# A change to a kernel

A Trainium2 kernel in raw Bass. Each change is traced through the code before it is run; then its result is given, and at the end why.

## The inputs

From the reference program:

~~~python
kernel_name = 'mk_perceiver_d1_seqx_r4_40e0aa'
~~~

The reference program's inputs, by name, type and shape:

~~~text
x: float32 [64, 32, 512]
ctx_512: float32 [64, 257, 128]
L0_xattn_Wq: float32 [2048, 512]
L0_xattn_w_kc_q: float32 [16, 128, 384]
L0_xattn_w_kc_kv: float32 [16, 128, 128]
L0_xattn_W_qr: float32 [16, 384, 64]
L0_xattn_W_kr: float32 [16, 128, 64]
L0_xattn_Wo: float32 [512, 2048]
L0_attn_basis_q: float32 [64, 512]
L0_attn_phase_q: float32 [512, 64]
L0_attn_amp_q: float32 [512, 64]
L0_attn_basis_k: float32 [64, 512]
L0_attn_phase_k: float32 [512, 64]
L0_attn_amp_k: float32 [512, 64]
L0_attn_basis_v: float32 [64, 512]
L0_attn_phase_v: float32 [512, 64]
L0_attn_amp_v: float32 [512, 64]
L0_attn_basis_o: float32 [64, 512]
L0_attn_phase_o: float32 [512, 64]
L0_attn_amp_o: float32 [512, 64]
L0_ffn_amp_w: float32 [512, 512]
L0_ffn_amp_b: float32 [512]
L0_ffn_ph_w: float32 [512, 512]
L0_ffn_ph_b: float32 [512]
L0_ffn_ent_w: float32 [2, 512, 2048]
L0_ffn_ent_b: float32 [2, 2048]
L0_ffn_ent_pw: float32 [2, 2048, 512]
L0_ffn_ent_pb: float32 [2, 512]
L0_ffn_path_w: float32 [2, 2, 512, 512]
L0_ffn_path_b: float32 [2, 2, 512]
L0_ffn_phase: float32 [2, 2, 512]
L0_ffn_ln3_g: float32 [2, 512]
L0_ffn_ln3_b: float32 [2, 512]
L0_ffn_ln4_g: float32 [2, 512]
L0_ffn_ln4_b: float32 [2, 512]
~~~

## The kernel

This version passes the check below. Parts that the changes do not touch are left out, as marked.

~~~python
from contextlib import ExitStack
import numpy as np
import concourse.bass as bass
from concourse import mybir
ALU = mybir.AluOpType
ACT = mybir.ActivationFunctionType
F32 = mybir.dt.float32
F32R = mybir.dt.float32r
AX_X = mybir.AxisListType.X
P = 128
B, S, D = 64, 32, 512
L, DC = 257, 128
H, K = 16, 128
DQ, R = 384, 64
HARM, HD = 64, 32
FE = 2048
TILES = B * S // P
BT = P // S
# ... lines 19 to 21 left out
HG = 4
EPS = 1e-5
PI = float(np.pi)
def wait(engine, sem, value):
    if isinstance(value, int) and value <= 0:
        return
    engine.wait_ge(sem, value)
# ... lines 29 to 41 left out
def low_part(nc, low, value, high):
    return nc.vector.tensor_tensor(low, value, high.bitcast(F32), ALU.subtract)
def query_path(nc, x_s, early, w_qr, w_kr, late, angle_q, centre_q, x1, spare, crossing, ident, eps, w_vo_dram, q_dram):
    with ExitStack() as ctx:
# ... lines 46 to 48 left out
        def sem(name):
            handle = ctx.enter_context(nc.semaphore(name))
            used.append(handle.num)
            return handle
# ... lines 53 to 215 left out
        def _(dve):
# ... lines 217 to 237 left out
            def rotate(i, J, k):
# ... lines 239 to 245 left out
                nc.vector.tensor_tensor(rot[:, k % 2], weight, angles, ALU.mult).then_inc(rot_ready, 1)
            def split_rot(n, k):
                dve.wait_ge(rot_rounded, n + 1)
                wait(dve, multiplied, n - 1)
                low_part(nc, rot_parts[1][:, k % 2], rot[:, k % 2], rot_parts[0][:, k % 2]).then_inc(rot_split, 1)
# ... lines 251 to 256 left out
            def split_vo(i, J):
                dve.wait_ge(vo_rounded, 2 * i + J + 1)
                low_part(nc, w_vo[1][:, J], ps[:, VO_BANK], w_vo[0][:, J]).then_inc(vo_split, 1)
# ... lines 260 to 318 left out
        def _(pe):
# ... lines 320 to 362 left out
            def carry(i, J, sign):
# ... lines 364 to 368 left out
                if first(i) and J == 1 and sign == 0:
                    pe.wait_ge(x_split, TILES)
# ... lines 371 to 417 left out
        def _(act):
            def normalise_group(g):
                act.wait_ge(x_measured, 4 * g + 4)
                nc.scalar.activation(deviation[:], moments[:, :, 1], ACT.Sqrt, bias=eps[:]).then_inc(x_rooted, 1)
# ... lines 422 to 425 left out
            def round_x(t):
                act.wait_ge(x_turned, t + 1)
                nc.scalar.activation(x_place(x_t[0], t), flipped(t), ACT.Copy).then_inc(x_rounded, 1)
            def round_keys(i, e):
                act.wait_ge(key_ready, 4 * i + e + 1)
                wait(act, multiplied, 8 * i + e - 3)
                nc.scalar.activation(key_parts[0][:, e], turned_raw[:, e % 2], ACT.Copy).then_inc(key_rounded, 1)
            def round_wq(i, ab):
                act.wait_ge(early_loaded[ab], 16 * (i + 1))
                wait(act, projected, 8 * i - 1 + ab)
                nc.scalar.activation(wq_parts[0][:, ab], raw_early[:, ab, 0:D].rearrange("p (c k) -> p c k", c=CD), ACT.Copy).then_inc(wq_rounded, 1)
            def round_rot(n, k):
                act.wait_ge(rot_ready, n + 1)
                wait(act, multiplied, n - 1)
                nc.scalar.activation(rot_parts[0][:, k % 2], rot[:, k % 2], ACT.Copy).then_inc(rot_rounded, 1)
            def copy_p(U, ab):
                act.wait_ge(multiplied, 4 * U + 2 * ab + 1)
                wait(act, m_stored, 4 * (U - 1) + 2 * ab + 2)
                nc.scalar.activation(p_sb[:, ab], ps[:, P_BANK], ACT.Copy).then_inc(p_copied, 1)
            def store_a(U, ab, sign):
                act.wait_ge(projected, 4 * U + 2 * sign + ab + 1)
                wait(act, reduced, 4 * (U - 1) + 2 * sign + 2)
                nc.scalar.activation(q_sb[:, ab, sign], ps[:, A_BANK + ab], ACT.Copy).then_inc(a_stored, 1)
            def store_qr(U, sign):
                act.wait_ge(reduced, 4 * U + 2 * sign + 2)
                wait(act, carried, 4 * (U - 1) + 2 * sign + 2)
                nc.scalar.activation(qr_sb[:, sign].rearrange("p b s -> p s b"), ps[:, QR_BANK].rearrange("p (s b) -> p s b", s=G),
                                     ACT.Copy).then_inc(qr_stored, 1)
            def store_qc(U, J, sign):
                base = BASES[J][sign]
                for ab in range(2):
# ... lines 457 to 460 left out
                    nc.scalar.activation(staged[:, :, ab, base:base + G], ps[:, QC_BANK + ab].rearrange("p (b s) -> p b s", b=B),
                                         ACT.Copy).then_inc(qc_stored, 1)
            def store_vo(i, J):
                act.wait_ge(vo_done, 2 * i + J + 1)
                wait(act, w_vo_out[J], 32 * i)
                nc.scalar.activation(w_vo[0][:, J], ps[:, VO_BANK], ACT.Copy).then_inc(vo_rounded, 1)
# ... lines 467 to 522 left out
            act.dma_start(angle[:], angle_q).then_inc(angle_loaded, 16)
            act.dma_start(raw_qr[:, 0].rearrange("p c r -> p (c r)"), w_qr[0]).then_inc(qr_loaded[0], 16)
            act.dma_start(centre[:], centre_q).then_inc(centre_loaded, 16)
            act.dma_start(raw_early[:, 0], early[0]).then_inc(early_loaded[0], 16)
# ... lines 527 to 546 left out
HOLO = CD * 3 * HARM + D
class HoloWeights:
    def __init__(self, spare, amp_nat, phase_nat, basis_o, amp_o, phase_o):
        self.amp_nat, self.phase_nat, self.basis_o, self.amp_o, self.phase_o = amp_nat, phase_nat, basis_o, amp_o, phase_o
# ... lines 551 to 553 left out
    def load(self, sp, loaded):
        nat = HOLO - D
        sp.dma_start(self.phase[:, 0:nat], self.phase_nat.rearrange("p t i -> p (t i)")).then_inc(loaded, 16)
        sp.dma_start(self.phase[:, nat:], self.phase_o).then_inc(loaded, 16)
        sp.dma_start(self.amp[:, 0:nat], self.amp_nat.rearrange("p t i -> p (t i)")).then_inc(loaded, 16)
        sp.dma_start(self.amp[:, nat:], self.amp_o).then_inc(loaded, 16)
        sp.dma_start(self.basis_out, self.basis_o).then_inc(loaded, 16)
class Crossing:
    def __init__(self, nc, ctx, cache_t, rope_kv):
        sb = lambda n, s: ctx.enter_context(nc.sbuf_tensor(n, s, F32))
        sem = lambda n: ctx.enter_context(nc.semaphore(n))
        self.cache_t, self.rope_kv = cache_t, rope_kv
# ... lines 566 to 579 left out
    def load(self, sp, b, u):
        at = bass.ds(b, 1)
        sp.dma_start(self.raw[u], self.cache_t[at].rearrange("b d l -> d (b l)")).then_inc(self.raw_loaded[u], 16)
        half = DC // 2
        for lo, hi in ((0, half), (half, 0)):
            sp.dma_start(self.swapped[u][lo:lo + half], self.cache_t[at, hi:hi + half].rearrange("b d l -> d (b l)")).then_inc(self.raw_loaded[u], 16)
    def first_queries(self, sp, q_dram):
        for u in range(2):
            sp.dma_start(self.q[:, u, 0:(H - 2) * S], q_dram[u, :, 0:H - 2].rearrange("d h s -> d (h s)")).then_inc(self.q_loaded[u], 16)
    W_VO_GROUPS = [0, H // 2, H - 2, H]
    def output_weights(self, sp, w_vo_dram, k):
        at = slice(self.W_VO_GROUPS[k], self.W_VO_GROUPS[k + 1])
        for part in range(2):
            sp.dma_start(self.w_vo[part][:, at].bitcast(F32), w_vo_dram[part][:, at]).then_inc(self.w_vo_loaded[k], 16)
    def rotate_first(self, nc, pool, part):
        pool.wait_ge(self.table_loaded, 16)
        pool.wait_ge(self.raw_loaded[0], 48)
        nc.gpsimd.tensor_tensor(part[:, 0], self.raw[0], self.table[:, 0], ALU.mult).then_inc(self.pool_chained, 1)
        nc.gpsimd.tensor_tensor(part[:, 1], self.swapped[0], self.table[:, 1], ALU.mult).then_inc(self.pool_chained, 1)
        pool.wait_ge(self.pool_chained, 2)
        nc.gpsimd.tensor_tensor(self.keys[:], part[:, 0], part[:, 1], ALU.add).then_inc(self.rotated, 1)
    def first(self, sp):
# ... lines 602 to 608 stand in the diff
        sem = lambda n: ctx.enter_context(nc.semaphore(n))
        CH = H // HG
        STEPS = 2 * BT
        PAIRS = 2 * B
        END = L - 1
        raw_later, swapped_later = sb("c_raw_later", [P, BT - 2, L]), sb("c_swapped_later", [P, BT - 2, L])
        crossing.raw += [raw_later[:, u] for u in range(BT - 2)]
        crossing.swapped += [swapped_later[:, u] for u in range(BT - 2)]
        table, raw, swapped = crossing.table, crossing.raw, crossing.swapped
        table_loaded, raw_loaded = crossing.table_loaded, crossing.raw_loaded
        part = sb("c_part", [P, 2, L])
# ... lines 620 to 625 stand in the diff
        total = sb("c_total", [P, 2, 2])
        inverse = sb("c_inverse", [P, 2, 2])
        e = sb("c_e", [P, 2, 2, L])
        e_t = pair("c_e_t", [P, 2, 2, H * S])
        ends = sb("c_ends", [P, 2, CH])
        ends_spread = sb("c_ends_spread", [P, 2, P * CH])
        whole = sb("c_whole", [P, 2, H * S])
        mixed = pair("c_mixed", [P, 2, H, BT, S])
        w_vo, w_vo_loaded = crossing.w_vo, crossing.w_vo_loaded
        scratch = sb("c_scratch", [P, D])
        row_sum, neg_mean, squares = (sb(f"c_{n}", [P, 1]) for n in ("row_sum", "neg_mean", "squares"))
        sc_ps = ctx.enter_context(nc.psum_tensor("c_sc_ps", [P, 4, D], F32))
# ... lines 638 to 647 stand in the diff
        ends_stored, ends_back = ([sem(f"c_{n}{v}") for v in range(2)] for n in ("ends_stored", "ends_back"))
        mix_done, mix_taken, mix_rounded, mix_split = (sem(f"c_{n}") for n in ("mix_done", "mix_taken", "mix_rounded", "mix_split"))
        warmed, rooted, inverted = sem("c_warmed"), sem("c_rooted"), sem("c_inverted")
        holo_loaded, holo_stepped, holo_cosined, holo_weighed = (sem(f"c_holo_{n}") for n in ("loaded", "stepped", "cosined", "weighed"))
        out_done, out_free, centred, squared, kept = (sem(f"c_{n}") for n in ("out_done", "out_free", "centred", "squared", "kept"))
        block = ctx.enter_context(nc.Block())
        q_in = q_dram.rearrange("b d h s -> b d (h s)")
        x_tiles = x.rearrange("(t p) d -> t p d", p=P)
        staged = x1[:, TILES // 2:].rearrange("p t d -> p (t d)").rearrange("p (b x) -> p b x", b=B)
# ... lines 657 to 666 left out
        def known(i, least):
            return not isinstance(i, int) or i >= least
        @block.sync
        def _(sp):
            def spread_ends(i, u):
                b, v = BT * i + u, u % 2
                at = bass.ds(b, 1)
                wait(sp, mix_taken, b - 1)
                sp.wait_ge(ended, 2 * b + 2)
# ... lines 676 to 684 stand in the diff
                    if isinstance(b, int) and b < 2:
                        continue
                    wait(sp, scored, 2 * (b - BT) + 2)
                    sp.dma_start(q[u][:, 0:(H - 2) * S], q_in[bass.ds(b, 1), :, 0:(H - 2) * S].rearrange("b d x -> d (b x)")).then_inc(q_loaded[u], 16)
                    sp.dma_start(q[u][:, (H - 2) * S:], staged[:, bass.ds(b, 1)].rearrange("p b x -> p (b x)")).then_inc(q_loaded[u], 16)
                    if known(i, 1):
                        spread_ends(i - 1, u)
                if isinstance(i, int) and i == TILES - 1:
                    for u in range(BT):
# ... lines 694 to 702 stand in the diff
            sp.wait_ge(x_loaded, 16 * TILES)
        @block.gpsimd
        def _(pool):
            pool.sem_clear(left_counted)
            pool.wait_ge(table_loaded, 16)
            def rotate(b, u, tile_of_b):
                pool.wait_ge(raw_loaded[u], 48 * (tile_of_b + 1))
                nc.gpsimd.tensor_tensor(part[:, 0], raw[u], table[:, 0], ALU.mult).then_inc(pool_chained, 1)
# ... lines 711 to 720 stand in the diff
                if half == 0:
                    wait(pool, ends_stored[v], 32 * i + 16 * (u // 2))
                nc.gpsimd.tensor_tensor(ends[:, v, 2 * half:2 * half + 2], e[:, half, :, END], inverse[:, half], ALU.mult).then_inc(ended, 1)
            def split_mixed(b, u, w):
                pool.wait_ge(mix_rounded, b + 1)
# ... lines 726 to 731 stand in the diff
                    b = BT * i + u
# ... lines 733 to 738 stand in the diff
            split_mixed(B - 1, BT - 1, 1)
        @block.vector
        def _(dve):
            def find_peak(n, v):
                dve.wait_ge(scored, n + 1)
                wait(dve, exped, n - 1)
                nc.vector.tensor_reduce(peak[:, v], sc_ps[:, 2 * v:2 * v + 2, 0:L], AX_X, ALU.max, negate=True).then_inc(peaked, 1)
            def normalise(n, v):
# ... lines 747 to 749 left out
                dve.wait_ge(dve_chained, n + 1)
                nc.vector.tensor_tensor(e[:, v, :, 0:END], e[:, v, :, 0:END], inverse[:, v].unsqueeze(2).to_broadcast([P, 2, END]), ALU.mult).then_inc(normed, 1)
            def split_turned(n, u, half):
                dve.wait_ge(et_rounded, n + 1)
                at = slice(2 * P * half, 2 * P * (half + 1))
# ... lines 755 to 761 stand in the diff
                dve.wait_ge(ends_back[v], 32 * i + 16 * (u // 2) + 16)
                wait(dve, mix_split, b - 1)
                spread = ends_spread[:, v].rearrange("p (x c) -> p c x", c=CH)
                by_chunk = lambda a: a.rearrange("p (c x) -> p c x", c=CH)
                nc.vector.scalar_tensor_tensor(by_chunk(whole[:, v]), spread, kv_t[u][:, END:L], by_chunk(mix_ps[:]),
                                               ALU.mult, ALU.add).then_inc(mix_taken, 1)
            def add_out(t):
# ... lines 769 to 772 left out
                nc.vector.scalar_tensor_tensor(row, out_ps[:], 1.0, row, ALU.mult, ALU.add, accum_out=row_sum[:]).then_inc(out_free, 1)
                dve.wait_ge(out_free, t + 1)
                nc.vector.tensor_scalar(neg_mean[:], row_sum[:], -1.0 / D, None, ALU.mult).then_inc(centred, 1)
            def keep_moments(t):
                dve.wait_ge(squared, t + 1)
                nc.vector.tensor_copy(stat[:, 0, bass.ds(t, 1)], neg_mean[:])
                nc.vector.tensor_copy(stat[:, 1, bass.ds(t, 1)], squares[:]).then_inc(kept, 1)
            def tile(i, w):
                for j in range(STEPS):
                    n, u, half = STEPS * i + j, j // 2, j % 2
                    b = BT * i + u
                    more = not (isinstance(n, int) and n == PAIRS - 1)
                    if more:
                        find_peak(n + 1, 1 - half)
                    if half == 1 and (u or known(i, 1)):
                        add_end(i - (u == 0), (u - 1) % BT)
# ... lines 789 to 802 stand in the diff
            phase, nat = holo.phase, HOLO - D
            parts = [(phase[:, 0:nat], crossing.q[:].rearrange("p u x -> p (u x)")[:, 0:nat]), (phase[:, nat:], q_later[:, 0])]
            for angle, turns in parts:
                nc.vector.tensor_scalar(turns, angle, 1.0 / (2 * PI), MAGIC, ALU.mult, ALU.add).then_inc(holo_stepped, 1)
            dve.wait_ge(holo_stepped, 2)
            for angle, turns in parts:
                nc.vector.tensor_scalar(turns, turns, MAGIC, None, ALU.subtract).then_inc(holo_stepped, 1)
            for n, turn in enumerate((TURN_HI, TURN_LO)):
                dve.wait_ge(holo_stepped, 2 * n + 4)
                for angle, turns in parts:
                    nc.vector.scalar_tensor_tensor(angle, turns, -turn, angle, ALU.mult, ALU.add).then_inc(holo_stepped, 1)
            add_end(TILES - 1, BT - 1)
            dve.wait_ge(rooted, 1)
            nc.vector.reciprocal(stat[:, 1, 0:TILES - 2], stat[:, 1, 0:TILES - 2]).then_inc(inverted, 1)
# ... lines 817 to 819 left out
            nc.vector.tensor_tensor(holo.amp, holo.amp, holo.phase, ALU.mult).then_inc(holo_weighed, 1)
# ... lines 821 to 825 left out
        def _(act):
            def exponential(n, v):
# ... lines 828 to 830 left out
                for c in range(2):
                    last = nc.scalar.activation(e[:, v, c], sc_ps[:, 2 * v + c, 0:L], ACT.Exp, bias=peak[:, v, c:c + 1],
                                                accum_out=total[:, v, c:c + 1])
                last.then_inc(exped, 1)
            def round_turned(n, b, u, half):
                act.wait_ge(turned, n + 1)
                if half == 0:
                    wait(act, mix_done, b - 1)
# ... lines 839 to 847 stand in the diff
                    wait(act, out_done, t - 1)
                nc.scalar.activation(mixed[0][:, w, :, u], whole[:, u % 2].rearrange("p (h s) -> p h s", h=H), ACT.Copy).then_inc(mix_rounded, 1)
            def square_row(t):
                act.wait_ge(centred, t + 1)
                row = x1[:, bass.ds(t, 1)].rearrange("p t d -> p (t d)")
                if isinstance(t, int) and t == 0:
                    act.wait_ge(warmed, 1)
                nc.scalar.activation(scratch[:], row, ACT.Square, bias=neg_mean[:], accum_out=squares[:]).then_inc(squared, 1)
            def tile(i, w):
                for j in range(STEPS):
                    n, u, half = STEPS * i + j, j // 2, j % 2
                    b = BT * i + u
# ... lines 860 to 873 stand in the diff
            nc.scalar.activation(holo.phase, holo.phase, ACT.Abs).then_inc(holo_cosined, 1)
            act.wait_ge(holo_cosined, 1)
            nc.scalar.activation(holo.phase, holo.phase, ACT.Sin, bias=half_pi[:], scale=-1.0).then_inc(holo_cosined, 1)
            act.wait_ge(kept, TILES - 2)
            nc.scalar.activation(stat[:, 1, 0:TILES - 2], stat[:, 1, 0:TILES - 2], ACT.Sqrt, bias=eps[:], scale=1.0 / D).then_inc(rooted, 1)
            for t in (TILES - 2, TILES - 1):
                square_row(t)
        @block.tensor
        def _(pe):
            def score(n, b, t, u, half):
                if half == 0:
                    pe.wait_ge(q_loaded[u], queries_in(u, t))
                    pe.wait_ge(rotated_, b + 1)
                wait(pe, exped, n - 1)
                for c in range(2):
                    at = slice((2 * half + c) * P, (2 * half + c + 1) * P)
                    last = nc.tensor.matmul(sc_ps[:, 2 * half + c, 0:L], q[u][:, at], kv_t[u], start=True, stop=True)
                last.then_inc(scored, 1)
            def turn_weights(n, half):
                pe.wait_ge(normed, n + 1)
                wait(pe, et_split, n)
                for c in range(2):
# ... lines 896 to 907 stand in the diff
                wait(pe, mix_taken, b)
                for k in range(2):
                    last = multiply_parts(nc, mix_ps[:], [a[:, u, k] for a in kv], [a[:, u % 2, k] for a in e_t], k == 0, k == 1)
                last.then_inc(mix_done, 1)
            def project(t, w, heads):
# ... lines 913 to 915 left out
                for h in heads:
                    if h in crossing.W_VO_GROUPS:
                        pe.wait_ge(w_vo_loaded[crossing.W_VO_GROUPS.index(h)], 32)
# ... lines 919 to 924 left out
            def tile(i, w):
                for j in range(STEPS):
                    n, u, half = STEPS * i + j, j // 2, j % 2
                    b = BT * i + u
                    if not (isinstance(n, int) and n == PAIRS - 1):
                        ahead = (j + 1) % STEPS
# ... lines 931 to 938 stand in the diff
                        project(i - 2, w, shares[j])
                    if half == 0 and (u or known(i, 1)):
                        mix(b - 1, (u - 1) % BT)
            score(0, 0, 0, 0, 0)
            in_tiles(pe, tile)
            mix(B - 1, BT - 1)
            project(TILES - 2, 0, range(11, H))
            project(TILES - 1, 1, range(H))
# ... lines 947 to 949 left out
def self_attention(nc, x1, stat, holo, basis_t, bias, ident, eps, loads):
    with ExitStack() as ctx:
        sb = lambda n, s: ctx.enter_context(nc.sbuf_tensor(n, s, F32))
        sem = lambda n: ctx.enter_context(nc.semaphore(n))
# ... lines 954 to 1004 left out
        def _(sp):
            sp.dma_start(basis[:], basis_t).then_inc(basis_loaded, 16)
            loads.first(sp)
        @block.gpsimd
        def _(pool):
            def body(i):
                for v in range(2):
# ... lines 1012 to 1017 left out
                    nc.gpsimd.tensor_tensor(xn[:, v], row_of(t), stat[:, 0, bass.ds(t, 1)].to_broadcast([P, D]), ALU.add).then_inc(fetched, 1)
                    pool.wait_ge(fetched, t + 1)
                    nc.gpsimd.tensor_tensor(xn[:, v], xn[:, v], stat[:, 1, bass.ds(t, 1)].to_broadcast([P, D]), ALU.mult).then_inc(normed, 1)
            repeat(pool, TURNS, body)
        @block.tensor
        def _(pe):
# ... lines 1024 to 1068 left out
            def mix(t):
                for done in (e_out_a, e_out_d, z_out_a, z_out_d):
                    pe.wait_ge(done, t + 1)
                for h in range(HH):
                    half = h % 2
# ... lines 1074 to 1116 left out
        def _(dve):
# ... lines 1118 to 1125 left out
            def weigh(t, v):
                dve.wait_ge(exped, t + 1)
                nc.vector.tensor_reduce(total[:, v], e[:, v], AX_X, ALU.add).then_inc(summed, 1)
# ... lines 1129 to 1131 left out
                nc.vector.tensor_tensor(e[:, v], e[:, v], inverse[:, v].unsqueeze(2).to_broadcast([P, HH, S]), ALU.mult).then_inc(weighed, 1)
# ... lines 1133 to 1151 left out
            def add(t):
# ... lines 1153 to 1156 left out
                nc.vector.tensor_scalar(neg_mean[:], row_sum[:], -1.0 / D, None, ALU.mult).then_inc(centred, 1)
            def keep(t):
                dve.wait_ge(squared, t + 1)
                nc.vector.tensor_copy(stat[:, 0, bass.ds(t, 1)], neg_mean[:])
                nc.vector.tensor_copy(stat[:, 1, bass.ds(t, 1)], squares[:]).then_inc(kept, 1)
            dve.sem_inc(kept, 1)
            dve.wait_ge(rooted_last, 1)
            nc.vector.reciprocal(stat[:, 1, TILES - 2:], stat[:, 1, TILES - 2:]).then_inc(inverted_last, 1)
            dve.wait_ge(weights_done, 2)
            nc.vector.tensor_scalar(score_w[:].rearrange("p (t r) j -> p r t j", r=4),
                                    ps[0:HARM, 2:6, 0:4 * HARM].rearrange("p r (t j) -> p r t j", t=4),
                                    float(np.float32(1.0) / np.sqrt(np.float32(HD))), None, ALU.mult).then_inc(score_w_out, 1)
# ... lines 1169 to 1173 left out
        def _(act):
            def take_input(t):
                act.wait_ge(turned, t + 1)
                wait(act, reduced_done, t)
                nc.scalar.activation(xn_t[:], ps[:, T_BANK].rearrange("p (c x) -> p c x", c=CD), ACT.Copy).then_inc(turned_out, 1)
# ... lines 1179 to 1190 left out
            def step(t, v, new=True, mid=True, old=True, ahead=True):
                if new:
                    act.wait_ge(u_done, 2 * t + 1)
                    wait(act, scored, t)
                    nc.scalar.activation(u_sb[:, 0], ps[:, U_BANK].rearrange("p (k b s) -> p b k s", k=HG, b=BT), ACT.Copy).then_inc(u_out_a, 1)
# ... lines 1196 to 1207 left out
                if mid:
                    act.wait_ge(ro_done, 2 * t)
                    wait(act, out_done, t - 1)
                    nc.scalar.activation(ro_sb, ps[:, P_BANK, 0:P], ACT.Copy).then_inc(ro_out, 1)
                if new:
                    act.wait_ge(z_done, 2 * t + 2)
                    wait(act, ro_done, 2 * t)
                    nc.scalar.activation(z_sb[:, 8:16].rearrange("p h j -> p (h j)"), ps[:, Z_BANK + 1], ACT.Copy).then_inc(z_out_a, 1)
                if ahead:
                    take_reduced(t + 1, 1 - v)
            nc.scalar.activation(stat[:, 1, TILES - 2:], stat[:, 1, TILES - 2:], ACT.Sqrt, bias=eps[:], scale=1.0 / D).then_inc(rooted_last, 1)
            act.wait_ge(weights_done, 2)
            places = value_w[HARM:2 * HARM].rearrange("p (c cp k kp) j -> p c cp k kp j", c=2, cp=2, k=2)
            for r in range(4):
                for c in range(2):
                    nc.scalar.activation(places[:, c, r % 2, :, r // 2],
                                         ps[HARM:2 * HARM, VALUE_BANKS[r], c * 2 * HARM:(c + 1) * 2 * HARM].rearrange("p (k j) -> p k j", k=2),
                                         ACT.Copy).then_inc(value_w_out, 1)
# ... lines 1226 to 1232 left out
class FoldLoads:
    def __init__(self, nc, ctx, paths, ent_in, ent_out, path, columns):
        sb = lambda n, s: ctx.enter_context(nc.sbuf_tensor(n, s, F32))
        sem = lambda n: ctx.enter_context(nc.semaphore(n))
# ... lines 1237 to 1253 left out
def fold_weights(nc, loads, path, rows, x2, stat, eps, spare, half_pi, folded, bias, out_norm, ident, gate):
    PH = LAYERS + LAYERS * PW
    with ExitStack() as ctx:
        sb = lambda n, s: ctx.enter_context(nc.sbuf_tensor(n, s, F32))
        sem = lambda n: ctx.enter_context(nc.semaphore(n))
# ... lines 1259 to 1370 left out
        def _(dve):
# ... lines 1372 to 1376 left out
            def sum_entangled(l, ks):
                for k in ks:
# ... lines 1379 to 1383 left out
                    nc.vector.scalar_tensor_tensor(sum_, right[:, slot], at, sum_, ALU.mult, ALU.add).then_inc(accumulated, 1)
                    dve.wait_ge(accumulated, l * CF + k + 1)
            def split_matrix(j, n, m):
                dve.wait_ge(rounded, CD * n + m + 1)
                low_part(nc, folded[1][:, j, m], raw[:, j % 2, m], folded[0][:, j, m]).then_inc(split, 1)
            def finish(j, n):
                matrix = raw[:, j % 2]
                for m in range(CD):
# ... lines 1392 to 1399 left out
                    nc.vector.tensor_scalar(matrix[:, m], matrix[:, m], col[:, GAIN + j * CD + m:GAIN + j * CD + m + 1], None, ALU.mult).then_inc(gained, 1)
# ... lines 1401 to 1407 left out
            nc.vector.reciprocal(stat[:, 1], stat[:, 1]).then_inc(inverted, 1)
# ... lines 1409 to 1419 left out
            nc.vector.tensor_scalar(phases[:], phases[:], float(np.sqrt(2.0)), None, ALU.mult).then_inc(modulated, 1)
            dve.wait_ge(modulated, 1)
            for l in range(LAYERS):
                for p in range(PW):
                    at = slice(32 * p, 32 * p + 1)
                    nc.vector.tensor_tensor(acc[at, 2 * l + 1], acc[at, 2 * l + 1], phases[at, l * PW + p], ALU.mult).then_inc(rows_weighed, 1)
# ... lines 1426 to 1436 left out
class GateWeights:
    def __init__(self, nc, ctx, paths, gate_w, gate_b):
# ... lines 1439 to 1442 left out
        self.loaded, self.fetched, self.normed = (ctx.enter_context(nc.semaphore(f"e_{n}")) for n in ("loaded", "fetched", "normed"))
# ... lines 1444 to 1447 left out
    def normalise_first(self, nc, pool, x2, stat):
        for u in range(4):
            nc.gpsimd.tensor_tensor(self.tiles[:, u], x2[:, u], stat[:, 0, u:u + 1].to_broadcast([P, D]), ALU.add).then_inc(self.fetched, 1)
            pool.wait_ge(self.fetched, u + 1)
            nc.gpsimd.tensor_tensor(self.tiles[:, u], self.tiles[:, u], stat[:, 1, u:u + 1].to_broadcast([P, D]), ALU.mult).then_inc(self.normed, 1)
        pool.wait_ge(self.normed, 4)
def feed_forward(nc, x2, stat, gate, spare, folded, bias, out_norm, eps, half_pi, ident, out):
    with ExitStack() as ctx:
        sb = lambda n, s, dtype=F32: ctx.enter_context(nc.sbuf_tensor(n, s, dtype))
        pair = lambda n, s: [sb(f"{n}_{part}", s, F32R) for part in ("high", "low")]
        sem = lambda n: ctx.enter_context(nc.semaphore(n))
        G, STEPS = 4, 4
        UNITS, TURNS = G * STEPS, TILES // G
        T = G * P
# ... lines 1462 to 1494 left out
        def _(sp):
            def body(i, final=False):
# ... lines 1497 to 1502 left out
                sp.dma_start(out.rearrange("(i u p) d -> i p u d", u=G, p=P)[bass.ds(i, 1)].rearrange("i p u d -> p (i u) d"),
                             x2[:, bass.ds(G * i, G)]).then_inc(stored, 16)
# ... lines 1505 to 1507 left out
        def _(pool):
            nc.gpsimd.memset(minus_quarter[:], -PI / 4).then_inc(preset, 1)
            def normalise_tiles(i):
                for u in range(G):
                    t = G * i + u
                    wait(pool, x_turned, t - G + 1)
                    nc.gpsimd.tensor_tensor(xn[:, u], row_of(t), stat[:, 0, bass.ds(t, 1)].to_broadcast([P, D]), ALU.add).then_inc(fetched, 1)
                    pool.wait_ge(fetched, t + 1)
                    nc.gpsimd.tensor_tensor(xn[:, u], xn[:, u], stat[:, 1, bass.ds(t, 1)].to_broadcast([P, D]), ALU.mult).then_inc(normed, 1)
            def shift_rows(i):
                for u in range(G):
                    t = G * i + u
                    pool.wait_ge(fetched, t + 1)
                    nc.gpsimd.tensor_tensor(row_of(t), row_of(t), out_norm[:, 1], ALU.add).then_inc(shifted, 1)
            def body(i, final=False):
# ... lines 1523 to 1525 left out
                for u in range(G - final):
                    pool.wait_ge(y_normed, UNITS * i + MM + u + 1)
                    nc.gpsimd.tensor_tensor(y[:, u], y[:, u], out_norm[:, 0], ALU.mult).then_inc(gained, 1)
# ... lines 1529 to 1599 left out
        def _(act):
            def round_weights(which, f, raw):
                nc.scalar.activation(tile_of(weights[0][:, which], f), tile_of(raw, f), ACT.Copy).then_inc(weights_rounded, 1)
            def round_input(i, u):
# ... lines 1604 to 1606 left out
                nc.scalar.activation(tile_of(xn_t[0], u), input_ps[:, u % 2].rearrange("p (c x) -> p c x", c=CD), ACT.Copy).then_inc(x_turned_out, 1)
            def make_gates(i):
# ... lines 1609 to 1616 left out
                nc.scalar.activation(angle[:], angle[:], ACT.Sin, bias=half_pi[:], scale=-1.0).then_inc(sined, 1)
# ... lines 1618 to 1620 left out
            def round_gated(i, u):
# ... lines 1622 to 1624 left out
                nc.scalar.activation(tile_of(h_t[0], u), tile_of(angle, u), ACT.Copy).then_inc(h_rounded, 1)
            def store_turned(i, q):
# ... lines 1627 to 1629 left out
                nc.scalar.activation(tile_of(h_t[0], u), turn_ps[:, q % 2].rearrange("p (c x) -> p c x", c=CD), ACT.Copy).then_inc(y_out, 1)
            def square(i, q):
# ... lines 1632 to 1636 left out
                nc.scalar.activation(deviation[:, u:u + 1], squares[:, u:u + 1], ACT.Sqrt, bias=eps[:], scale=1.0 / D).then_inc(rooted, 1)
# ... lines 1638 to 1664 left out
        def _(dve):
            def split_weights(which, f, raw):
                dve.wait_ge(weights_rounded, CD * which + f + 1)
                low_part(nc, tile_of(weights[1][:, which], f), tile_of(raw, f), tile_of(weights[0][:, which], f)).then_inc(weights_split, 1)
            def split_input(i, u):
                dve.wait_ge(x_turned_out, G * i + u + 1)
                low_part(nc, tile_of(xn_t[1], u), input_ps[:, u % 2].rearrange("p (c x) -> p c x", c=CD), tile_of(xn_t[0], u)).then_inc(x_split, 1)
            def apply_gates(i):
                dve.wait_ge(sined, i + 1)
                for f in range(CD):
                    dve.wait_ge(sigmad, CD * i + f + 1)
                    nc.vector.scalar_tensor_tensor(angle[:, f], angle[:, f], float(np.sqrt(2.0)), sigma[:, f], ALU.mult, ALU.mult).then_inc(h_ready, 1)
            def split_gated(i, u):
                dve.wait_ge(h_rounded, G * i + u + 1)
                low_part(nc, tile_of(h_t[1], u), tile_of(angle, u), tile_of(h_t[0], u)).then_inc(h_split, 1)
            def split_turned(i, q):
                u = q % G
                dve.wait_ge(y_out, MM * i + q + 1)
                low_part(nc, tile_of(h_t[1], u), turn_ps[:, q % 2].rearrange("p (c x) -> p c x", c=CD), tile_of(h_t[0], u)).then_inc(y_split, 1)
            def take(i, q):
# ... lines 1685 to 1691 left out
                nc.vector.scalar_tensor_tensor(y[:, u], mm_ps[:, q % 4], 1.0, bias[:, j], ALU.mult, ALU.add, accum_out=total[:, u:u + 1]).then_inc(biased, 1)
                dve.wait_ge(biased, n + 1)
                nc.vector.tensor_scalar(neg_mean[:, u:u + 1], total[:, u:u + 1], -1.0 / D, None, ALU.mult).then_inc(centred, 1)
            def normalise(i, q):
# ... lines 1696 to 1699 left out
                nc.vector.tensor_scalar(y[:, u], y[:, u], neg_mean[:, u:u + 1], rstd[:, u:u + 1], ALU.add, ALU.mult).then_inc(y_normed, 1)
            def add_row(i, u):
# ... lines 1702 to 1704 left out
                nc.vector.tensor_tensor(row_of(t), row_of(t), y[:, u], ALU.add).then_inc(summed, 1)
# ... lines 1706 to 1735 left out
                if not final:
                    split_gated(i + 1, G - 1)
                normalise(i, UNITS - 1)
            repeat_to_last(dve, TURNS, body)
            add_row(TURNS - 1, G - 2)
# ... lines 1741 to 1747 stand in the diff
    ends_dram = nc.dram_tensor("end_weights", (B, P, H // HG), F32, kind="Internal").ap()
    with ExitStack() as ctx:
        sb = lambda n, s: ctx.enter_context(nc.sbuf_tensor(n, s, F32))
        ident = sb("ident", [P, P])
        stat = sb("stat", [P, 2, TILES])
        eps = sb("eps", [P, 1])
        half_pi = sb("half_pi", [P, 1])
        ready = ctx.enter_context(nc.semaphore("ident_ready"))
        with nc.Block() as block:
            @block.gpsimd
            def _(pool):
                nc.gpsimd.memset(ident[:], 0.0).then_inc(ready, 1)
                nc.gpsimd.memset(eps[:], EPS).then_inc(ready, 1)
                nc.gpsimd.memset(half_pi[:], PI / 2).then_inc(ready, 1)
                pool.wait_ge(ready, 3)
                nc.gpsimd.affine_select(out=ident[:], in_=ident[:], compare_op=ALU.not_equal, fill=1.0,
                                        base=0, pattern=[[-1, P]], channel_multiplier=1).then_inc(ready, 1)
                pool.wait_ge(ready, 4)
        x1 = sb("x1", [P, TILES, D])
        spare = sb("spare", [P, 2 * HOLO + CD * HARM])
        holo = HoloWeights(spare, amp_nat, phase_nat, basis_o, amp_o, phase_o)
        with ExitStack() as scope:
# ... lines 1770 to 1776 stand in the diff
        gate = GateWeights(nc, ctx, paths, gate_w, gate_b)
        with ExitStack() as fold_scope:
            loads = FoldLoads(nc, fold_scope, paths, ent_in, ent_out, path, columns)
            self_attention(nc, x1, stat, holo, basis_t, bias, ident, eps, loads)
            fold_weights(nc, loads, path, rows, x1, stat, eps, spare, half_pi, folded, bias, out_norm, ident, gate)
        feed_forward(nc, x1, stat, gate, spare, folded, bias, out_norm, eps, half_pi, ident, out)
def rope_tables(length, dim):
    inv = (1.0 / 10000.0 ** (np.arange(0, dim, 2, dtype=np.float32) / np.float32(dim))).astype(np.float32)
    f = np.arange(length, dtype=np.float32)[:, None] * inv[None, :]
# ... lines 1786 to 1788 left out
def kernel(**inputs):
# ... lines 1790 to 1792 left out
    sin_k, cos_k = rope_tables(L, DC)
    swap_q = (np.arange(DQ) + DQ // 2) % DQ
    sign_q = np.where(np.arange(DQ) < DQ // 2, -1.0, 1.0)
    frequency = np.repeat((1.0 / 10000.0 ** (np.arange(0, DQ, 2, dtype=np.float32) / np.float32(DQ))).astype(np.float32), 2).astype(np.float64)
    away = frequency[:, None] * (np.arange(S // 2) + 0.5)
    middle = frequency * ((S - 1) / 2)
    by_chunk = lambda a: np.stack(a).astype(np.float32).reshape(len(a), CQ, P, -1).transpose(2, 0, 1, 3)
    angle_q = by_chunk([np.cos(away), np.sin(away)])
# ... lines 1801 to 1806 stand in the diff
    late = np.concatenate([g["xattn_w_kc_kv"], g["xattn_Wo"].T.reshape(H, K, D)], axis=2)
    by_row = lambda a: a.reshape(CD, P, -1).transpose(1, 0, 2)
    three = lambda kind: by_row(np.concatenate([g[f"attn_{kind}_{n}"] for n in "qkv"], axis=1))
    column = lambda a: a.reshape(-1, P).T
    gains = [np.ones(D, np.float32), g["ffn_ln3_g"][0], g["ffn_ln4_g"][0], g["ffn_ln3_g"][1]]
    offsets = [np.zeros(D, np.float32), g["ffn_ln3_b"][0], g["ffn_ln4_b"][0], g["ffn_ln3_b"][1]]
    columns = np.concatenate([column(a) for a in (*gains, *offsets, *g["ffn_ent_b"])], axis=1)
    rows_ = np.concatenate([g["ffn_ent_pb"], g["ffn_path_b"].reshape(-1, D), g["ffn_phase"].reshape(-1, D),
                            g["ffn_ln4_g"][1:], g["ffn_ln4_b"][1:]])
# ... lines 1816 to 1821 stand in the diff
        "basis_t": by_row(np.concatenate([g[f"attn_basis_{n}"].T for n in "qvkk"], axis=1)),
        "basis_o": by_row(g["attn_basis_o"].T), "amp_o": np.tile(g["attn_amp_o"].T, (2, 1)), "phase_o": np.tile(g["attn_phase_o"].T, (2, 1)),
        "ent_in": ent(g["ffn_ent_w"].transpose(0, 2, 1)), "ent_out": ent(g["ffn_ent_pw"]),
        "path": g["ffn_path_w"].reshape(2, 2, CD, P, D).transpose(0, 3, 1, 2, 4),
        "columns": columns, "rows": rows_,
        "gate_w": np.stack([by_row(g["ffn_ph_w"]), by_row(g["ffn_amp_w"])], axis=1),
        "gate_b": np.stack([column(g["ffn_ph_b"]), column(g["ffn_amp_b"])], axis=1),
# ... lines 1829 to 1836 left out
~~~

## The check

Each version is built for the chip and then run in the instruction-level simulator with its race detector on. The run must end, and the outputs must be finite and agree with the reference within bounds. A version can fail by a data race, a semaphore race, a deadlock, NaN or inf, wrong values, a read of memory that it has not written, or a refusal by the build. The simulator fills memory that was never written with NaN and refuses most reads of bytes that still belong to an earlier tile.

## Change 1, to the kernel above

~~~diff
--- before.py
+++ after.py
@@ -602,7 +602,7 @@
         sp.dma_start(self.table[:], self.rope_kv).then_inc(self.table_loaded, 16)
         for u in range(2):
             self.load(sp, u, u)
-def cross_attention(nc, crossing, holo, x, q_dram, w_vo_dram, ends_dram, x1, stat, ident, eps, half_pi, left_counted):
+def cross_attention(nc, crossing, holo, x, cache_n, rope_n, q_dram, w_vo_dram, ends_dram, x1, spare, stat, ident, eps, half_pi, left_counted):
     with ExitStack() as ctx:
         sb = lambda n, s, dtype=F32: ctx.enter_context(nc.sbuf_tensor(n, s, dtype))
         pair = lambda n, s: [sb(f"{n}_{part}", s, F32R) for part in ("high", "low")]
@@ -620,6 +620,8 @@
         kv_later = sb("c_kv_t", [P, BT - 1, L])
         kv_t = [crossing.keys[:]] + [kv_later[:, u] for u in range(BT - 1)]
         kv = pair("c_kv", [P, BT, 2, P])
+        own = spare[:, 0:2048].rearrange("p (n k d) -> p n k d", n=8, k=2)
+        own_table, own_raw, own_part, own_kv = own[:, 0:2], [own[:, 2 + v] for v in range(2)], own[:, 4:6], [own[:, 6 + v] for v in range(2)]
         q_later = sb("c_q", [P, BT - 2, H * S])
         q = [crossing.q[:, u] for u in range(2)] + [q_later[:, u] for u in range(BT - 2)]
         peak = sb("c_peak", [P, 2, 2])
@@ -638,10 +640,11 @@
         et_ps = ctx.enter_context(nc.psum_tensor("c_et_ps", [P, D], F32))
         mix_ps = ctx.enter_context(nc.psum_tensor("c_mix_ps", [P, D], F32))
         out_ps = ctx.enter_context(nc.psum_tensor("c_out_ps", [P, D], F32))
-        kv_ps = ctx.enter_context(nc.psum_tensor("c_kv_ps", [P, D], F32))
         x_loaded = sem("c_x_loaded")
         q_loaded, rotated_, pool_chained = crossing.q_loaded, crossing.rotated, crossing.pool_chained
-        kv_turned, kv_rounded, kv_split = (sem(f"c_{n}") for n in ("kv_turned", "kv_rounded", "kv_split"))
+        own_table_loaded, own_chained, own_ready, kv_rounded, kv_split = (
+            sem(f"c_{n}") for n in ("own_table_loaded", "own_chained", "own_ready", "kv_rounded", "kv_split"))
+        own_loaded = [sem(f"c_own_loaded{v}") for v in range(2)]
         scored, peaked, exped, normed = sem("c_scored"), sem("c_peaked"), sem("c_exped"), sem("c_normed")
         turned, et_rounded, et_split, dve_chained = sem("c_turned"), sem("c_et_rounded"), sem("c_et_split"), sem("c_dve_chained")
         ended = sem("c_ended")
@@ -676,9 +679,14 @@
                 sp.dma_start(ends_dram[at].rearrange("b p c -> p (b c)"), ends[:, v]).then_inc(ends_stored[v], 16)
                 sp.wait_ge(ends_stored[v], 32 * i + 16 * (u // 2) + 16)
                 sp.dma_start(ends_spread[:, v], ends_dram[at].rearrange("b p c -> b (p c)").to_broadcast([P, P * CH])).then_inc(ends_back[v], 16)
+            def load_own(b, u):
+                sp.dma_start(own_raw[u % 2], cache_n[bass.ds(b, 1)].rearrange("b p k d -> p (b k) d")).then_inc(own_loaded[u % 2], 16)
             def tile(i, w):
                 for u in range(BT):
                     b = BT * i + u
+                    if not (isinstance(b, int) and b < 2):
+                        wait(sp, own_chained, 2 * (b - 2) + 2)
+                        load_own(b, u)
                     if known(i, 1):
                         wait(sp, rotated_, b - BT + 1)
                         crossing.load(sp, b, u)
@@ -694,9 +702,13 @@
                         sp.wait_ge(q_loaded[u], queries_in(u, i))
                 sp.dma_start(x1[:, bass.ds(i, 1)].rearrange("p t d -> p (t d)"),
                              x_tiles[bass.ds(i, 1)].rearrange("t p d -> p (t d)")).then_inc(x_loaded, 16)
+            sp.dma_start(own_table, rope_n).then_inc(own_table_loaded, 16)
+            for u in range(2):
+                load_own(u, u)
             for u in range(2, BT):
                 crossing.load(sp, u, u)
             in_tiles(sp, tile)
+            sp.wait_ge(kv_split, B)
             holo.load(sp, holo_loaded)
             for u in range(BT):
                 spread_ends(TILES - 1, u)
@@ -711,10 +723,20 @@
                 nc.gpsimd.tensor_tensor(part[:, 1], swapped[u], table[:, 1], ALU.mult).then_inc(pool_chained, 1)
                 pool.wait_ge(pool_chained, 2 * b + 2)
                 wait(pool, scored, 2 * (b - BT) + 2)
-                wait(pool, kv_turned, b - BT + 1)
                 wait(pool, mix_taken, b - BT + 1)
                 nc.gpsimd.tensor_tensor(kv_t[u], part[:, 0], part[:, 1], ALU.add).then_inc(rotated_, 1)
                 pool.wait_ge(rotated_, b + 1)
+            def rotate_own(b, u, t):
+                half = DC // 2
+                pool.wait_ge(own_loaded[u % 2], 32 * t + 16 * (u // 2) + 16)
+                wait(pool, own_ready, 2 * b)
+                nc.gpsimd.tensor_tensor(own_part[:, 0], own_raw[u % 2], own_table[:, 0], ALU.mult).then_inc(own_chained, 1)
+                nc.gpsimd.tensor_tensor(own_part[:, 1], own_raw[u % 2], own_table[:, 1], ALU.mult).then_inc(own_chained, 1)
+                pool.wait_ge(own_chained, 2 * b + 2)
+                wait(pool, kv_split, b - 1)
+                for lo, hi in ((0, half), (half, 0)):
+                    nc.gpsimd.tensor_tensor(own_kv[u % 2][:, :, lo:lo + half], own_part[:, 0, :, lo:lo + half], own_part[:, 1, :, hi:hi + half],
+                                            ALU.add).then_inc(own_ready, 1)
             def keep_ends(n, i, u, half):
                 pool.wait_ge(normed, n + 1)
                 v = u % 2
@@ -726,6 +748,9 @@
                 nc.gpsimd.tensor_tensor(mixed[1][:, w, :, u], whole[:, u % 2].rearrange("p (h s) -> p h s", h=H),
                                         mixed[0][:, w, :, u].bitcast(F32), ALU.subtract).then_inc(mix_split, 1)
             rotate(1, 1, 0)
+            pool.wait_ge(own_table_loaded, 16)
+            for u in range(2):
+                rotate_own(u, u, 0)
             def tile(i, w):
                 for j in range(STEPS):
                     n, u, half = STEPS * i + j, j // 2, j % 2
@@ -733,6 +758,8 @@
                     keep_ends(n, i, u, half)
                     if half == 0 and not (isinstance(b, int) and b + 2 >= B):
                         rotate(b + 2, (u + 2) % BT, i + (u + 2) // BT)
+                    if half == 1 and not (isinstance(b, int) and b + 2 >= B):
+                        rotate_own(b + 2, (u + 2) % BT, i + (u + 2) // BT)
                     if half == 1 and (u or known(i, 1)):
                         split_mixed(b - 1, (u - 1) % BT, w if u else 1 - w)
             in_tiles(pool, tile)
@@ -755,7 +782,7 @@
                 low_part(nc, e_t[1][:, u % 2, :, at], et_ps[:].rearrange("p (k x) -> p k x", k=2), e_t[0][:, u % 2, :, at]).then_inc(et_split, 1)
             def split_kv(b, u):
                 dve.wait_ge(kv_rounded, b + 1)
-                low_part(nc, kv[1][:, u], kv_ps[:, 0:2 * P].rearrange("p (k x) -> p k x", k=2), kv[0][:, u]).then_inc(kv_split, 1)
+                low_part(nc, kv[1][:, u], own_kv[u % 2], kv[0][:, u]).then_inc(kv_split, 1)
             def add_end(i, u):
                 b, v = BT * i + u, u % 2
                 dve.wait_ge(mix_done, b + 1)
@@ -789,14 +816,15 @@
                     if more:
                         normalise(n + 1, 1 - half)
                     split_turned(n, u, half)
-                    if half == 0:
-                        split_kv(b, u)
+                    if half == 0 and not (isinstance(b, int) and b + 1 >= B):
+                        split_kv(b + 1, (u + 1) % BT)
                     if j == 2 and known(i, 2):
                         add_out(i - 2)
                     if j == 4 and known(i, 2):
                         keep_moments(i - 2)
             find_peak(0, 0)
             normalise(0, 0)
+            split_kv(0, 0)
             in_tiles(dve, tile)
             dve.wait_ge(holo_loaded, 80)
             dve.wait_ge(scored, 2 * B)
@@ -839,9 +867,9 @@
                 nc.scalar.activation(e_t[0][:, u % 2, :, 2 * P * half:2 * P * (half + 1)], et_ps[:].rearrange("p (k x) -> p k x", k=2),
                                      ACT.Copy).then_inc(et_rounded, 1)
             def round_kv(b, u):
-                act.wait_ge(kv_turned, b + 1)
+                act.wait_ge(own_ready, 2 * b + 2)
                 wait(act, mix_done, b - BT + 1)
-                nc.scalar.activation(kv[0][:, u], kv_ps[:, 0:2 * P].rearrange("p (k x) -> p k x", k=2), ACT.Copy).then_inc(kv_rounded, 1)
+                nc.scalar.activation(kv[0][:, u], own_kv[u % 2], ACT.Copy).then_inc(kv_rounded, 1)
             def round_mixed(b, u, t, w):
                 act.wait_ge(mix_taken, b + 1)
                 if u == 0:
@@ -860,14 +888,15 @@
                     if not (isinstance(n, int) and n == PAIRS - 1):
                         exponential(n + 1, 1 - half)
                     round_turned(n, b, u, half)
-                    if half == 0:
-                        round_kv(b, u)
+                    if half == 0 and not (isinstance(b, int) and b + 1 >= B):
+                        round_kv(b + 1, (u + 1) % BT)
                     if half == 1 and (u or known(i, 1)):
                         round_mixed(b - 1, (u - 1) % BT, i if u else i - 1, w if u else 1 - w)
                     if j == 3 and known(i, 2):
                         square_row(i - 2)
             nc.scalar.activation(scratch[:, 0:1], ident[:, 0:1], ACT.Exp).then_inc(warmed, 1)
             exponential(0, 0)
+            round_kv(0, 0)
             in_tiles(act, tile)
             round_mixed(B - 1, BT - 1, TILES - 1, 1)
             act.wait_ge(holo_stepped, 8)
@@ -896,12 +925,6 @@
                     for k in range(2):
                         last = nc.tensor.transpose(et_ps[:, (2 * k + c) * P:(2 * k + c + 1) * P], e[:, half, c, k * P:(k + 1) * P], ident[:])
                 last.then_inc(turned, 1)
-            def turn_kv(b, u):
-                pe.wait_ge(rotated_, b + 1)
-                wait(pe, kv_split, b)
-                for k in range(2):
-                    last = nc.tensor.transpose(kv_ps[:, k * P:(k + 1) * P], kv_t[u][:, k * P:(k + 1) * P], ident[:])
-                last.then_inc(kv_turned, 1)
             def mix(b, u):
                 pe.wait_ge(et_split, 2 * b + 2)
                 pe.wait_ge(kv_split, b + 1)
@@ -931,8 +954,6 @@
                         t = i + (j + 1) // STEPS
                         score(n + 1, BT * t + ahead // 2, t, ahead // 2, ahead % 2)
                     turn_weights(n, half)
-                    if half == 0:
-                        turn_kv(b, u)
                     if j >= 3 and known(i, 1):
                         project(i - 1, 1 - w, shares[j])
                     if j < 3 and known(i, 2):
@@ -1741,7 +1762,7 @@
             dve.wait_ge(y_normed, UNITS * TURNS)
             nc.vector.tensor_tensor(y[:, G - 1], y[:, G - 1], out_norm[:, 0], ALU.mult).then_inc(gained, 1)
             add_row(TURNS - 1, G - 1)
-def perceiver_block(nc, x, x_s, cache_t, early, w_qr, w_kr, late, angle_q, centre_q, rope_kv, amp_nat, phase_nat, basis_t, basis_o, amp_o, phase_o,
+def perceiver_block(nc, x, x_s, cache_t, cache_n, rope_n, early, w_qr, w_kr, late, angle_q, centre_q, rope_kv, amp_nat, phase_nat, basis_t, basis_o, amp_o, phase_o,
                     ent_in, ent_out, path, columns, rows, gate_w, gate_b, out):
     q_dram = nc.dram_tensor("carried_queries", (B, DC, H, S), F32, kind="Internal").ap()
     w_vo_dram = [nc.dram_tensor(f"output_weights_{part}", (P, H, D), F32, kind="Internal").ap() for part in ("high", "low")]
@@ -1770,7 +1791,7 @@
             crossing = Crossing(nc, scope, cache_t, rope_kv)
             used = query_path(nc, x_s, early, w_qr, w_kr, late, angle_q, centre_q, x1, spare, crossing, ident, eps, w_vo_dram, q_dram)
             left_counted = range(min(used), max(used) + 1)
-            cross_attention(nc, crossing, holo, x, q_dram, w_vo_dram, ends_dram, x1, stat, ident, eps, half_pi, left_counted)
+            cross_attention(nc, crossing, holo, x, cache_n, rope_n, q_dram, w_vo_dram, ends_dram, x1, spare, stat, ident, eps, half_pi, left_counted)
         folded = [ctx.enter_context(nc.sbuf_tensor(f"folded_{part}", [P, 4, CD, D], F32R)) for part in ("high", "low")]
         bias, out_norm = sb("bias", [P, 4, D]), sb("out_norm", [P, 2, D])
         paths = sb("paths", [P, PW, CD, D])
@@ -1801,6 +1822,7 @@
     centre_q = by_chunk([np.cos(middle), sign_q * np.sin(middle), -np.sin(middle), sign_q * np.cos(middle)])[..., 0]
     sign_k = np.where(np.arange(DC) < DC // 2, np.float32(-1), np.float32(1))
     rope_kv = np.stack([cos_k.T, (sin_k * sign_k).T], axis=1)
+    by_key = lambda a: a[:, :L - 1].reshape(len(a), 2, P, DC).transpose(0, 2, 1, 3)
     rows = lambda a, c: a.reshape(H, c, P, -1).transpose(0, 2, 1, 3).reshape(H, P, -1)
     keys_q = g["xattn_w_kc_q"].transpose(0, 2, 1)
     early = np.concatenate([rows(g["xattn_Wq"].reshape(H, K, D).transpose(0, 2, 1), CD), rows(keys_q, CQ), rows(keys_q[:, swap_q], CQ)], axis=2)
@@ -1816,6 +1838,7 @@
     ent = lambda a: a.reshape(2, CF, P, D).transpose(0, 2, 1, 3)
     arrays = {
         "x": g["x"].reshape(B * S, D), "x_s": g["x"].transpose(1, 0, 2).reshape(B * S, D), "cache_t": g["ctx_512"].transpose(0, 2, 1),
+        "cache_n": by_key(g["ctx_512"]), "rope_n": by_key(np.stack([cos_k, np.roll(sin_k * sign_k, DC // 2, axis=1)])).transpose(1, 0, 2, 3),
         "early": early, "w_qr": rows(g["xattn_W_qr"], CQ), "w_kr": g["xattn_W_kr"].transpose(0, 2, 1).reshape(H // 2, P, DC), "late": late,
         "angle_q": angle_q, "centre_q": centre_q, "rope_kv": rope_kv,
         "amp_nat": three("amp"), "phase_nat": three("phase"),
~~~

### Trace

1. The hunks, in order.
   - Signature of `cross_attention`: adds `cache_n`, `rope_n`, `spare`.
   - Views: `own = spare[:, 0:2048]` split into a table (slots 0-1), raw (2, 3), part (4-5) and kv (6, 7).
   - PSUM and semaphores: `kv_ps` and `kv_turned` go; `own_table_loaded`, `own_chained`, `own_ready`, `own_loaded[2]` come.
   - SP: `load_own`, a table load, two early loads, and `sp.wait_ge(kv_split, B)` before `holo.load`.
   - Pool: the `kv_turned` wait goes; `rotate_own` comes, in the prologue for b = 0, 1 and in the loop for b+2.
   - DVE and ACT: `split_kv` and `round_kv` read `own_kv[u % 2]`, run one batch ahead, with a prologue call for b = 0.
   - PE: `turn_kv` and its call go.
   - Host: `by_key`, `cache_n`, `rope_n`; two new parameters and the new call.

2. Do the views fit? `HOLO = CD * 3 * HARM + D`. The pattern `"p (c k) -> p c k", c=CD` on D columns and `reshape(CD, P, -1)` give CD = 4, so HOLO = 768 + 512 = 1280 and spare has 2560 + 256 = 2816 columns. 2048 = 8·2·128 fits. Each raw or kv slot is [128, 2, 128]; table and part are [128, 2, 2, 128]. No SBUF is added, and one PSUM tensor disappears.

3. Host layout. `cache_t` is `ctx_512` transposed to b, d, l, so `ctx_512` is [64, 257, 128]. `by_key` takes 256 keys to [64, 2, 128, 128], then [b, p, k, d], with key = k·128 + p. The removed transpose put `kv_t[u][:, k * P:(k + 1) * P]` into rows p of half k: the same key order. `rope_n` goes [2, 257, 128] to [2, p, k, d] to [p, 2, k, d], matching `own_table`. `load_own` flattens `p (b k) d` with b of size 1, giving [128, 2, 128], equal to its destination. The argument order `cache_t, cache_n, rope_n, early` agrees between parameters and dictionary; the code that binds them is left out.

4. Does the rotation agree with the score keys? The old form gives raw[d]·cos[d] + raw[d±64]·ss[d], with ss = sin·sign. The new second part is raw[d]·rolled[d], and `np.roll(..., DC // 2)` gives rolled[d] = ss[d±64]. For lo = 0 the add reads part1 at 64..127: raw[d+64]·ss[(d+128) mod 128] = raw[d+64]·ss[d]. For lo = 64 it reads part1 at 0..63, symmetrically. The values agree. Column 256 is still handled by `kv_t[u][:, END:L]` in `add_end`.

5. Are the operands legal? `rotate_own` touches only SBUF, so GpSimd, which cannot reach PSUM, is never handed a PSUM operand. `round_kv` copies F32 [128, 2, 128] into an F32R tile. `low_part` has two SBUF inputs, both starting at partition 0, so the quadrant hazard that the Trainium skill describes under VectorE does not arise.

6. Load counts, BT = 4. Batch b = 4t+u is load number 2t + u//2 + 1 of its parity. The wait is `32 * t + 16 * (u // 2) + 16`: b = 0 gives 16, b = 2 gives 32, b = 4 (t = 1) gives 48, b = 63 (t = 15, u = 3) gives 512 = 32 loads. In the loop the call passes `i + (u + 2) // BT`, so at u = 2 the tile number rises as it should. Can two loads of one parity share the count in flight? `wait(sp, own_chained, 2 * (b - 2) + 2)` holds load b until both multiplies of b-2 completed, and those waited for load b-2. This is the full-count-per-slot discipline the Trainium skill asks for on DMA semaphores, and it also protects `own_raw` from overwrite.

7. `own_part` and `own_kv`. Batch c first waits `own_ready >= 2c`, so both adds of c-1 are complete before part is rewritten. The Trainium skill warns that consecutive Pool instructions are no barrier; `pool.wait_ge(own_chained, 2 * b + 2)` stands between multiplies and adds. For kv slot c % 2 the last user is c-2; `wait(pool, kv_split, b - 1)` with b = c means c-1 splits, batches 0..c-2. Each split waited for `kv_rounded`, so ACT has also read it. c = 0 and 1 skip, with nothing earlier in the slot. The two adds write disjoint halves, and ACT waits for 2b+2, which the next batch cannot reach early since it waits for that value itself.

8. `kv[0]` and `kv[1]` slots. `round_kv(b)` waits `mix_done >= b - 3`: at b = 4, 1, so batch 0 is mixed before slot 0 is rewritten. `split_kv` follows through `kv_rounded`. PE's `mix` still waits `kv_split >= b + 1`. Prologue 0 plus b+1 for b = 0..62 gives 64 rounds and splits, in order. That needs a static last tile, the same requirement as `n == PAIRS - 1`; `in_tiles` itself is left out.

9. The removed `kv_turned` wait protected `kv_t[u]` from rewrite while PE transposed it. Remaining readers are `score` and `add_end`, covered by `scored >= 2 * (b - BT) + 2` and `mix_taken >= b - BT + 1`. PE's `rotated_` wait remains in `score`. Nothing printed waits on `kv_turned` any longer.

10. Does spare get overwritten by `holo.load`? SP now waits `kv_split >= 64`. The chain is own load, multiplies, `own_ready`, `kv_rounded`, `kv_split`; after the 64th split no reader or writer of the own views remains, the table included. Earlier in the block, holo's views are used only after `holo_loaded`. `query_path` used spare before; its end is left out, but SP already begins this block with unguarded loads into freshly allocated tensors.

11. Is there a cycle? First trips: SP issues the table and both raw loads without waiting, and Pool produces `own_ready` 4 after `rotate(1, 1, 0)`. Load 2 needs `own_chained` 2, from the prologue. ACT's `round_kv(0, 0)` needs `own_ready` 2, and DVE's `split_kv(0, 0)` follows.
    Middle, b = 20: ACT and DVE at half 0 want batch 21. Pool rotates it at batch 19 half 1, after `keep_ends(19)` (normed, already made), `rotate(21)` and `split_mixed(17)`. `rotate(21)` needs `mix_taken` 18, from `add_end(17)` in DVE's batch 18, which needs the ends that SP returns in its iteration 21. That iteration opens with `load_own(21)`, needing batch 19's multiplies, done by Pool at batch 17 half 1. Those need load 19 and `kv_split` 18, the latter from DVE batch 16. Every edge leads to an earlier batch.
    The split at batch 19 needs `kv_split` 20, for batches up to 19, from DVE batch 18: earlier again. Last: at b = 61 Pool rotates 63; at 62 and 63 it stops, and ACT and DVE stop after 63.

12. Semaphore clear at Pool's start: could `pool.sem_clear(left_counted)` catch the new semaphores, which SP increments at once? ACT already increments `warmed` immediately in this block, unordered with that clear, so this block's numbers cannot simply reuse the cleared range. The allocator is not printed, and four more numbers are taken; that remains a small doubt and cannot be followed further.

13. Weighing. No fault appears in values, counts, reuse or progress. The riskiest access is the reuse of `own_kv[u % 2]`, two slots shared by Pool, ACT and DVE, closed by `wait(pool, kv_split, b - 1)`; the hand-back of spare is closed by `sp.wait_ge(kv_split, B)`. The forecast is a pass, with remaining doubt on the left-out ends of `query_path` and on semaphore numbering.

Verdict before the run: it passes the check (chance of passing: 85 in 100).

### Result

The version deadlocked.

~~~text
DeadlockException: Deadlock detected!
simulate(): machine quiescent with 6 timeline(s) still parked — deadlock:
  Core 0: DVE waits for SP, SP waits for DVE.
  The program has branches, so an instruction said to be still to come may never run.
  Core 0: DVE is stuck at I-4282 (EventSemaphore, just before kernel.py:793): c_ends_back0 (Sem184) is 480 and must be >= 496. SP I-2817 (DMACopy, kernel.py:681) would add 16, but comes 7 instructions after I-2808, where SP is stuck; 1 more instruction would add to it.
  Core 0: SP is stuck at I-2808 (DMACopy, kernel.py:556): c_kv_split (Sem170) is 63 and must be >= 64. DVE I-4302 (TensorTensor, kernel.py:43) would add 1, but comes 12 instructions after I-4282, where DVE is stuck.
  Core 0: PE is stuck at I-5985 (EventSemaphore, just before kernel.py:926): c_normed (Sem176) is 124 and must be >= 125. DVE I-4288 (TensorTensor, kernel.py:778) would add 1, but comes 4 instructions after I-4282, where DVE is stuck; 3 more instructions would add to it.
  Core 0: PL is stuck at I-3528 (TensorTensor, kernel.py:748): c_mix_rounded (Sem188) is 60 and must be >= 61. ACT I-4952 (Activation, kernel.py:877) would add 1, but comes 1 instruction after I-4951, where ACT is stuck; 3 more instructions would add to it.
  Core 0: ACT is stuck at I-4951 (EventSemaphore, just before kernel.py:877): c_mix_taken (Sem187) is 60 and must be >= 61. DVE I-4283 (TensorScalarPtr, kernel.py:793) would add 1, but comes 1 instruction after I-4282, where DVE is stuck; 3 more instructions would add to it.
~~~

## Trying a fix

DVE stands in `add_end(15, 0)`, batch 60: `ends_back[0]` is 480 and it asks 32·15 + 16 = 496. The missing 16 comes from `spread_ends(TILES - 1, 0)`, which SP issues only after the added `sp.wait_ge(kv_split, B)` and `holo.load`. SP holds at the load with `kv_split` 63. The 64th split is `split_kv(63)`, issued by DVE at batch 62, half 0, while `add_end` of batch 60 comes at batch 61, half 1. So each waits for the other; PE, Pool and ACT only follow. `holo.load` overwrites `spare`, so it has to stay behind the 64th split, but the wait must not stand before the last tile's first spread. Moving wait and load together behind that loop keeps the guard and restores the spreads; dropping the wait would let the load overwrite live keys.

~~~diff
--- before.py
+++ after.py
@@ -709,8 +709,8 @@
                 crossing.load(sp, u, u)
             in_tiles(sp, tile)
+            for u in range(BT):
+                spread_ends(TILES - 1, u)
             sp.wait_ge(kv_split, B)
             holo.load(sp, holo_loaded)
-            for u in range(BT):
-                spread_ends(TILES - 1, u)
             sp.wait_ge(x_loaded, 16 * TILES)
         @block.gpsimd
~~~

From the other engines the last spreads need at most `ended` 128 and `mix_taken` 62, both produced inside the tile loops. `holo_loaded` is first awaited by DVE after `in_tiles`, so no new cycle appears; the closing `add_end(TILES - 1, BT - 1)` finds its spread already issued. The 64th split still guards `spare`. No space or count changes. What remains is a fault in the tail that the deadlock hid; that risk looks small. Chance of passing: 92 in 100.

The patched version passed the check.

The run confirms that the wait cycle is gone and that no second fault shows in the check; the patched version was not run on a chip. The patch cures the fault, and `spare` stays guarded. It gives up an overlap: `holo.load` now also stands behind the last spread's waits, `mix_taken` 62 and `ended` 128 among them, although the split it needs depends on none of the spreads after the first.

## Why change 1 failed

A wait for a loop's final count may stand only behind whatever the counting engine still needs from the waiting engine, directly or through other engines, to reach that count. This follows from the order of the calls: DVE calls `add_end` at j = 3 and the last `split_kv` at j = 4, so SP's first spread of the last tile has to come before its wait. Before the change, nothing between `in_tiles(sp, tile)` and `spread_ends` held `holo.load` back, so the spreads followed freely.

A chip would hang too (not run): the Trainium skill lists an unsatisfiable set of semaphore waits as a cause of hangs.

The trace in hindsight. Step 11 went wrong. It traced a middle trip, b = 20, where the spread for batch 17 is issued inside SP's own loop, and concluded "Every edge leads to an earlier batch." For the last trips it followed only Pool, ACT and DVE ("at 62 and 63 it stops") and left out SP's tail, where the spreads for batches 60 to 63 followed the new wait. Step 10 judged `sp.wait_ge(kv_split, B)` only as protection of `spare` and assumed that the 64th split would arrive. Step 11 also has a smaller slip, which plays no part here: batch 19's multiplies wait for `own_ready` 38, and only its adds wait for `kv_split` 18. Its sentence "The split at batch 19 needs `kv_split` 20" names the wrong instruction, also without effect here: the adds for batch 21, which Pool issues at batch 19, wait for that count, while DVE's split there waits for `kv_rounded` 21.

The printed lines that decided it were the loop `for u in range(BT):` with `spread_ends(TILES - 1, u)` below the wait, and DVE's two calls at half 0 and half 1. Step 13's "No fault appears in values, counts, reuse or progress" repeats the error. The doubt in step 12 plays no part in the message, and the patched version does not change that clear.

To carry over. When a change puts a wait for a loop's final count into an engine's code after the loop, list what that engine still has to issue below it, and check in the last trip whether the counting engine needs any of that, directly or through another engine, before its final increment.
